# A change to a kernel

A Trainium2 kernel in raw Bass. Each change is traced through the code before it is run; then its result is given, and at the end why.

## The inputs

The reference program's inputs, by name, type and shape:

~~~text
L0_attn_x: float32 [4, 1024, 128]
L0_attn_Wq: float32 [6, 128, 128]
L0_attn_bq: float32 [6, 128]
L0_attn_Wk: float32 [6, 128, 128]
L0_attn_bk: float32 [6, 128]
L0_attn_Wv: float32 [6, 128, 128]
L0_attn_bv: float32 [6, 128]
L0_attn_Wo: float32 [6, 128, 128]
L0_attn_bo: float32 [6, 128]
L0_attn_omega: float32 [6, 8, 8]
L0_attn_g1: float32 [6, 128]
L0_attn_be1: float32 [6, 128]
L0_attn_W1: float32 [6, 128, 512]
L0_attn_bf1: float32 [6, 512]
L0_attn_W2: float32 [6, 512, 128]
L0_attn_bf2: float32 [6, 128]
L0_attn_g2: float32 [6, 128]
L0_attn_be2: float32 [6, 128]
L0_ffn_qweights: int32 [6, 128, 128]
L0_ffn_scales: float32 [6, 128, 8]
L0_ffn_biases: float32 [6, 128]
L0_ffn_lora_a: float32 [6, 32, 128]
L0_ffn_lora_b: float32 [6, 128, 32]
L0_ffn_ln_gamma: float32 [3, 128]
L0_ffn_ln_beta: float32 [3, 128]
~~~

## The kernel

This version passes the check below. Parts that the changes do not touch are left out, as marked.

~~~python
import concourse.bass as bass
from concourse import mybir
# ... lines 3 to 8 stand in the diff
LAYERS, HEADS, D, FF, DH, M2 = 6, 16, 128, 512, 8, 8
SEQ, NBLK, CH = 4, 8, 128
TOK = SEQ * CH
TASKS = LAYERS * NBLK
HT_ = HEADS // 2
SLOT = 16
# ... lines 15 to 20 stand in the diff
S_X = float(DH) ** -0.25
DEN = 8
RA = 3 * 128 + 2
RC = FF + FT
STEPS = [("T0", 5, "C"), ("T1", 6, "C"), ("QP", 7, "A"), ("KP", 5, "A"), ("AT", 6, "C"), ("LQ0", 7, "A"),
         ("LQ1", 5, "A"), ("WO", 6, "C"), ("LK0", 7, "A"), ("LK1", 5, "A"), ("VP", 6, "A"), ("HT", 7, "C"),
         ("W1_0", 5, "C"), ("XD", 6, "D"), ("W1_1", 7, "C"), ("W1_2", 5, "C"), ("W1_3", 6, "C"),
         ("W2", 7, "C"), ("KT0", 5, "A"), ("KT1", 6, "A")]
LAG = {"A": 1, "B": 0, "C": -1, "D": -2}
LIMIT = {"A": TASKS, "B": TASKS, "C": TASKS, "D": TASKS - NBLK + 3}
FIRST, LAST = -1, TASKS
# ... lines 32 to 35 left out
BANK = {s: b for s, b, _ in STEPS}
class It:
    def __init__(self, base, k=None):
        self.base, self.k = base, k
    def val(self, rate, off):
        v = rate * self.base + off
        return v if self.k is None else self.k * (2 * rate) + v
    def active(self, stage):
        return 0 <= self.base + LAG[stage] < LIMIT[stage]
    def par(self, stage):
        return (self.base + LAG[stage]) % 2
    def layer(self, stage):
        b = self.val(1, LAG[stage])
        return b // NBLK
# ... lines 50 to 52 left out
    def prev(self):
        return It(self.base - 1, self.k)
# ... lines 55 to 65 left out
def wait(eng, sem, value):
    if isinstance(value, int) and value <= 0:
        return
    eng.wait_ge(sem, value)
# ... lines 70 to 73 left out
def norm_of_step(it, back=0):
# ... lines 75 to 81 left out
        for par in range(2):
# ... lines 83 to 85 left out
def wait_apart(eng, sem, value, scratch):
    wait(eng, sem, value)
    eng.memset(scratch, 0.0)
def sandwich(nc, x, Wq, bq, Wk, bk, Wv, bv, Wo, bo, omega, g1, be1, W1, bf1, W2, bf2, g2, be2,
             qw, qscale, qbias, lora_a, lora_b, ln_g, ln_b, out):
    ctx = ExitStack()
    def sb(name, shape, dt=F32):
        return ctx.enter_context(nc.sbuf_tensor(name, shape, dt))
    def sem(name):
        return ctx.enter_context(nc.semaphore(name))
    with ctx:
        XT = sb("x_feat", [128, NBLK, TOK])
        XK = sb("x_tok", [128, NBLK, SEQ, D])
        WA = sb("w_rec_a", [128, LAYERS, RA])
# ... lines 100 to 113 stand in the diff
        IDN = sb("identity", [128, 128])
        TRI = sb("causal", [128, 128])
        BDM = sb("head_blocks", [128, 128])
        HM8 = sb("head_of_row", [128, HT_])
        PARM = sb("head_parity", [128, 2])
# ... lines 119 to 129 stand in the diff
        SF = sb("state_full", [128, SEQ, 2, 128])
        SK = sb("state_masked", [128, SEQ, 2, 128])
        MK = sb("keep_blocks", [128, 128])
        OS = sb("attn_num_den", [128, SEQ, 2, CH])
        DN = sb("den", [128, 2, 32])
        AK = sb("attn_tok", [128, SEQ, D])
        AF = sb("attn_feat", [128, TOK])
        R = sb("ln_in", [128, SEQ, D])
        N = sb("ln_out", [128, SEQ, D])
# ... lines 139 to 141 left out
        RS = sb("ln_rstd", [128, SEQ])
        NM = sb("ln_minus_mean", [128, SEQ])
# ... lines 144 to 150 stand in the diff
        CARRY = sb("wait_carrier", [128, 2])
        NMV = sb("norm_mean_var", [128, 2, SEQ, 2])
        NNM = sb("norm_minus_mean", [128, 2, SEQ])
        NVE = sb("norm_var_eps", [128, 2, SEQ])
        NRS = sb("norm_rstd", [128, 2, SEQ])
        NSH = sb("norm_shift", [128, 2, SEQ])
        P = ctx.enter_context(nc.psum_tensor("banks", [128, 8, 512], F32))
        def rows(table, l):
            return table[:, l, :].unsqueeze(1).to_broadcast([128, SEQ, D])
# ... lines 160 to 163 left out
        w_in = sem("w_in"); q_tables_in = sem("q_tables_in"); q_in = sem("q_in"); x0_in = sem("x0_in")
        consts = sem("consts"); zeroed = sem("zeroed")
# ... lines 166 to 180 left out
        l1_full = sem("first_product_full"); l1_added = sem("first_product_ready")
        gt_full = sem("normed_feat_full"); gelu_done = sem("gelu_ready"); l2_full = sem("second_product_full")
# ... lines 183 to 189 stand in the diff
        LBT = PQ[0:32, 0].rearrange("p a b -> p (a b)")[:, 0:NW * D].rearrange("p (w d) -> p w d", w=NW)
        QSC = XS[:, 0:8 * NW].rearrange("p (w g) -> p w g", w=NW)
# ... lines 192 to 198 stand in the diff
        NQ = [free[:, 3 + j].rearrange("p (s e) -> p s e", s=SEQ) for j in range(2)]
        HFQ = free[:, 5]
        GF = free[:, 6]
        filled = {b: sem(f"bank{b}_filled") for b in (5, 6, 7)}
        drained = {b: sem(f"bank{b}_drained") for b in (5, 6, 7)}
        scores_full = sem("scores_full")
        scores_masked = sem("scores_masked")
        av_done = sem("av_done")
        o_copied = sem("o_copied")
        state_full = sem("state_full")
# ... lines 209 to 215 stand in the diff
        den_step = sem("den_step")
        ln_in = sem("ln_in_ready")
# ... lines 218 to 226 left out
        ln_out = sem("ln_out_ready")
        h1b_ready = sem("h1b_ready")
# ... lines 229 to 234 stand in the diff
            n = fills(step, it)
            wait(eng, drained[BANK[step]], n - 1 if isinstance(n, int) else n + -1)
        def pipeline(eng, body):
            pairs(eng, FIRST, LOOP0, LOOPS, LAST, body)
        def v_dense(par, s, t):
            return VP[:, par, s, HT_ * t:HT_ * t + HT_, :].rearrange("p (a b) (q c) -> p a (b q) c", b=2, c=SLOT)[:, :, 0::3, :]
        def bank4(s):
            return P[:, 4, 256 * (s % 2):256 * (s % 2) + 256].rearrange("p (t i) -> p t i", t=2)
        with nc.Block() as block:
            @block.sync
            def _(sp):
                blocks = x.rearrange("s (p i) f -> p i s f", i=CH)
                sp.dma_start(XK[:, 0], blocks[0]).then_inc(x_first, 16)
                for s in range(SEQ):
                    sp.dma_start(XK[:, 1:, s, :], x_dram[s][:, 1:, :]).then_inc(x_rest, 16)
                sp.dma_start(BO[:, 0:LAYERS, :], bo.partition_broadcast(128)).then_inc(bo_in, 16)
                sp.dma_start(WV[:, :, :], Wv.rearrange("l d e -> d l e")).then_inc(wv_in, 16)
                sp.dma_start(BV[:, :, :], bv.partition_broadcast(128)).then_inc(wv_in, 16)
                sp.dma_start(WO[:, :, :], Wo.rearrange("l d e -> d l e")).then_inc(w_in, 16)
                sp.dma_start(WC[:, :, 0:FF], W1.rearrange("l d f -> d l f")).then_inc(w_in, 16)
                with nc.allow_non_contiguous_dma(reason="small tables by feature"):
                    for t in range(FT):
# ... lines 257 to 270 stand in the diff
                    full(sp, "QP", last_read)
                    full(sp, "KP", last_read)
# ... lines 273 to 280 stand in the diff
                sp.dma_start(QSC, qscale.rearrange("w o g -> o w g")).then_inc(q_in, 16)
                sp.dma_start(LA, lora_a.rearrange("w r d -> r w d")).then_inc(q_in, 16)
                sp.dma_start(LB, lora_b.rearrange("w o r -> o w r")).then_inc(q_in, 16)
                out_blocks = out.rearrange("s (p i) f -> p i s f", i=CH)
                for p in range(NBLK):
                    sp.wait_ge(out_ready, p + 1)
                    sp.dma_start(out_blocks[p], XK[:, p]).then_inc(stored, 16)
                sp.wait_ge(stored, 16 * NBLK)
            @block.tensor
            def _(pe):
                pe.wait_ge(consts, 4)
                def transpose_input(it):
                    wait(pe, n_out, it.val(1, NORM_IN + 1))
                    wait(pe, pre_xt, it.val(1, -1))
                    for s in range(SEQ):
                        ins = nc.tensor.transpose(P[:, it.base % 2, CH * s:CH * s + CH], XN[it.base % 2][:, s, :],
                                                  IDN[:, :])
                    ins.then_inc(pre_t, 1)
                pairs(pe, 0, 2, NBLK // 2 - 1, NBLK - 1, transpose_input)
                pe.wait_ge(pre_xt, NBLK)
# ... lines 301 to 319 stand in the diff
                    par = it.par("B")
                    o = bank4(s)
                    if s == 0:
                        emptied(pe, "VP", it.prev())
                        wait(pe, state_ready, it.val(2, 0))
                        wait(pe, state_added, it.val(2, 0))
                    if s == 2 and it.base < TASKS - 1:
# ... lines 327 to 333 left out
                    for sub in range(4):
                        for g in range(4):
                            t, h = sub // 2, 8 * (sub // 2) + 2 * g + sub % 2
                            ins = nc.tensor.matmul(o[32 * g:32 * g + 32, t, :], VP[:, par, s, h, :],
                                                   SM[:, s % 2, g, sub, :], start=False, stop=(sub % 2 == 1),
                                                   skip_group_check=True)
                    ins.then_inc(av_done, 1)
                def state(it, j):
                    par = it.par("B")
# ... lines 343 to 345 left out
                    for s in (2 * j, 2 * j + 1):
                        for t in range(2):
                            ins = nc.tensor.matmul(bank4(s)[:, t, :], KTK[:, s, t, :], v_dense(par, s, t),
                                                   start=True, stop=True, skip_group_check=True)
                    ins.then_inc(state_full, 1)
# ... lines 351 to 357 left out
                def logits(it, step, n):
                    claim(pe, step, it)
                    emptied(pe, "QP" if n < 2 else "KP", it)
                    fill(step, it, nc.tensor.matmul(P[:, BANK[step], :], CA[:, 256:384], QS[:, n, :],
                                                    start=True, stop=True))
                def transposes(it, step, srcs):
                    claim(pe, step, it)
                    for n, src in enumerate(srcs):
                        ins = nc.tensor.transpose(P[:, BANK[step], CH * n:CH * n + CH], src, IDN[:, :])
                    fill(step, it, ins)
# ... lines 368 to 375 stand in the diff
                    for w in range(NW):
                        ins = nc.tensor.transpose(P[0:32, w // 4, D * (w % 4):D * (w % 4) + D], LB[:, w, :], IDN[:, :])
                    ins.then_inc(lb_t, 1)
                def effective_weights():
                    pe.wait_ge(dq_step, 2)
                    pe.wait_ge(lb_sb, 2)
                    for w in range(NW):
                        dst = P[:, 2 + w // 4, D * (w % 4):D * (w % 4) + D]
                        nc.tensor.matmul(dst, QW[:, w, :], IDN[:, :], start=True, stop=False)
                        ins = nc.tensor.matmul(dst, LA[:, w, :], LBT[:, w, :], start=False, stop=True)
                    ins.then_inc(we_ps, 1)
                def layers(it):
                    A, B, C, Dd = (it.active(x) for x in "ABCD")
                    if it.base == 0:
                        pe.wait_ge(consts, ALL_CONSTS)
                    if it.base == 1:
                        pe.wait_ge(w_in, W_DMAS)
# ... lines 393 to 416 left out
                    if C:
                        claim(pe, "WO", it)
                        emptied(pe, "AT", it)
                        for s in range(SEQ):
                            ins = nc.tensor.matmul(P[:, BANK["WO"], CH * s:CH * s + CH], AF[:, CH * s:CH * s + CH],
# ... lines 422 to 435 left out
                    if A:
# ... lines 437 to 440 left out
                        for s in range(SEQ):
                            ins = nc.tensor.matmul(P[:, BANK["VP"], CH * s:CH * s + CH], XS[:, CH * s:CH * s + CH],
                                                   WV[:, it.layer("A"), :], start=True, stop=True)
                        fill("VP", it, ins)
                    if B:
                        scores(it, 2, 1)
                    if C:
                        wait(pe, ln_out, it.val(2, -1))
                        transposes(it, "HT", [H1[:, s, :] for s in range(SEQ)])
# ... lines 450 to 456 stand in the diff
                        transposes(it, "XD", [X2[:, s, :] for s in range(SEQ)])
                    if B and it.base < TASKS - 1:
                        state(it, 0)
                    if B:
                        scores(it, 3, 0)
                    if C:
                        first_product(it, 1)
                    if B:
                        scores(it, 3, 1)
                    if C:
                        first_product(it, 2)
                    if B:
                        attend(it, 2)
                    if C:
                        first_product(it, 3)
                    if B:
# ... lines 473 to 484 stand in the diff
                        state(it, 1)
                    if A:
                        emptied(pe, "LK0", it)
                        for j in range(2):
                            transposes(it, f"KT{j}", [PK[:, t, CH * s:CH * s + CH]
                                                      for s in (2 * j, 2 * j + 1) for t in range(2)])
                pipeline(pe, layers)
                def q_step(it):
                    if 0 <= it.base < STEPS_Q:
                        pe.wait_ge(ht_copied, it.val(1, 1))
                        wait(pe, l1_added, it.val(1, 0))
                        for s in range(SEQ):
                            ins = nc.tensor.matmul(P[:, 2, CH * s:CH * s + CH], HFQ[:, CH * s:CH * s + CH],
                                                   WE[:, it.val(1, 0) // NBLK * 2, :], start=True, stop=True)
                        ins.then_inc(l1_full, 1)
                    if it.base >= 2:
                        pe.wait_ge(n_out, norm_of_step(it, 2) + 1)
                        wait(pe, gelu_done, it.val(1, -2))
                        for s in range(SEQ):
                            ins = nc.tensor.transpose(P[:, 1, CH * s:CH * s + CH], NQ[it.base % 2][:, s, :], IDN[:, :])
                        ins.then_inc(gt_full, 1)
                    if it.base + 1 < STEPS_Q:
                        pe.wait_ge(hs_ready, it.val(1, 2))
                        wait(pe, ht_copied, it.val(1, 1))
                        for s in range(SEQ):
                            ins = nc.tensor.transpose(P[:, 0, CH * s:CH * s + CH], HS[:, s, :], IDN[:, :])
                        ins.then_inc(ht_full, 1)
                    if it.base >= 2:
                        pe.wait_ge(gelu_done, it.val(1, -1))
                        wait(pe, h_ready, it.val(1, NBLK - 2))
                        for s in range(SEQ):
                            ins = nc.tensor.matmul(P[:, 3, CH * s:CH * s + CH], GF[:, CH * s:CH * s + CH],
# ... lines 517 to 521 left out
            def _(act):
# ... lines 523 to 529 left out
                def norm(n, par, dst, src):
                    wait(act, n_shift, n + 1)
                    for s in range(SEQ):
                        ins = nc.scalar.activation(dst[:, s, :], src[:, s, :], ACT.Identity,
                                                   bias=NSH[:, par, s:s + 1], scale=NRS[:, par, s:s + 1])
# ... lines 535 to 540 left out
                def copy_out(it, step, dst, func=ACT.Copy, **kw):
                    full(act, step, it)
                    nc.scalar.activation(dst, P[:, BANK[step], :], func, **kw).then_inc(drained[BANK[step]], 1)
# ... lines 544 to 546 left out
                def lora_b_by_rank():
                    act.wait_ge(lb_t, 1)
                    for i, ws in enumerate((slice(0, 4), slice(4, NW))):
                        nc.scalar.activation(LBT[:, ws, :].rearrange("p w d -> p (w d)"),
                                             P[0:32, i, 0:D * (ws.stop - ws.start)], ACT.Copy).then_inc(lb_sb, 1)
                def effective_weights():
                    act.wait_ge(we_ps, 1)
                    for i, ws in enumerate((slice(0, 4), slice(4, NW))):
                        nc.scalar.activation(WE[:, ws, :].rearrange("p w d -> p (w d)"),
                                             P[:, 2 + i, 0:D * (ws.stop - ws.start)], ACT.Copy).then_inc(we_sb, 1)
                def lines_squares(it, step, n):
                    full(act, step, it)
                    src, col = P[:, BANK[step], :], 384 + n
                    for half in range(2):
                        hr = slice(64 * half, 64 * half + 64)
                        nc.scalar.activation(QS[0:64, 2 * n + half, :], src[hr, :], ACT.Identity,
                                             bias=CA[hr, col:col + 1], scale=S_X)
# ... lines 564 to 569 stand in the diff
                                         ACT.Copy).then_inc(o_copied, 1)
                def layers(it):
                    A, B, C, Dd = (it.active(x) for x in "ABCD")
                    if A:
                        lines_squares(it, "QP", 0)
                        lines_squares(it, "KP", 1)
                    if C:
                        copy_out(it, "AT", AF[:, :])
                    if it.base == TASKS:
                        lora_b_by_rank()
                    if A:
                        copy_out(it, "LQ0", PQ[:, it.par("A"), 0, :], ACT.Exp)
                        copy_out(it, "LQ1", PQ[:, it.par("A"), 1, :], ACT.Exp)
                    if C:
                        wait(act, ln_shift, it.val(1, 0))
                        wait(act, ln_out, it.val(2, -2))
                        for s in range(SEQ):
                            ins = nc.scalar.activation(N[:, s, :], R[:, s, :], ACT.Identity, bias=SHF[:, s:s + 1],
# ... lines 588 to 620 stand in the diff
                    if A:
                        for j in range(2):
                            copy_out(it, f"KT{j}", KTK[:, 2 * j:2 * j + 2].rearrange("p a b c -> p (a b c)"))
                act.wait_ge(om_step, 3)
                act.wait_ge(bias_done, 1)
                nc.scalar.activation(CA[:, :], WA[:, 0, :], ACT.Copy).then_inc(wa_ready, 1)
                pipeline(act, layers)
                def norm_step(it, back):
                    par = (it.base - back) % 2
                    wait(act, gt_full, it.val(1, -back - 1))
                    norm(norm_of_step(it, back), par, NQ[par], RQ[par])
                def q_step(it):
                    if it.base >= 2:
# ... lines 634 to 636 left out
                        nc.scalar.activation(GF[:, :], P[:, 1, :], ACT.Gelu, bias=QG[:, 1, bass.ds(blk, 1)],
                                             scale=QG[:, 0, bass.ds(blk, 1)]).then_inc(gelu_done, 1)
# ... lines 639 to 660 left out
            def _(dve):
# ... lines 662 to 713 left out
                def divide(it, j):
# ... lines 715 to 720 left out
                    nc.vector.tensor_tensor(AK[:, 2 * j:2 * j + 2, :].rearrange("p s (h d) -> p (s h) d", d=DH),
                                            t[:, :, 0:DH], DN[:, 1, :].unsqueeze(2).to_broadcast([128, 32, DH]),
                                            ALU.mult).then_inc(drained[BANK[f"T{j}"]], 1)
                def statistics(it, n):
                    for s in range(SEQ):
                        nc.vector.bn_stats(ST[:, s, :], R[:, s, :]).then_inc(ln_stats, 1)
                    wait_apart(dve, ln_stats, it.val(8, 4 * n - 8), CARRY[:, 0:1])
# ... lines 728 to 730 left out
                    nc.vector.tensor_scalar(VE[:, :], MV[:, :, 1], LN_EPS, None, ALU.add).then_inc(ln_var, 1)
                    if n == 1:
                        wait(dve, ln_shift, it.val(1, -1))
                        nc.vector.tensor_scalar(NM[:, :], MV[:, :, 0], -1.0, None, ALU.mult).then_inc(ln_nm, 1)
                def normalise(it):
                    wait(dve, ln_rstd, it.val(2, 0))
                    wait(dve, ln_out, it.val(2, -1))
                    for s in range(SEQ):
# ... lines 739 to 744 stand in the diff
                    m = it.val(1, 0)
                    sf = SF[:, 2 * j:2 * j + 2].rearrange("p a b c -> p (a b c)")
                    nc.vector.scalar_tensor_tensor(sf, sf, KEEP[:, bass.ds(m, 1)], P[:, 4, :],
                                                   ALU.mult, ALU.add).then_inc(state_added, 1)
                def values(it):
                    full(dve, "VP", it)
                    for s in range(SEQ):
                        dst = VP[:, it.par("A"), s].rearrange("p (a b) (q c) -> p a (b q) c", b=2, c=SLOT)
                        ins = nc.vector.tensor_tensor(
# ... lines 754 to 756 left out
                    ins.then_inc(drained[BANK["VP"]], 1)
                def residual(it, step, other):
                    full(dve, step, it)
                    nc.vector.tensor_tensor(R[:, :, :], P[:, BANK[step], :].rearrange("p (s e) -> p s e", s=SEQ),
                                            other, ALU.add).then_inc(drained[BANK[step]], 1)
# ... lines 762 to 780 left out
                def layers(it):
                    A, B, C, Dd = (it.active(x) for x in "ABCD")
                    if A:
                        emptied(dve, "XD", it.prev())
                        full(dve, "VP", it.prev())
                        nc.vector.tensor_copy(XS[:, :], XT[:, it.blk("A"), :]).then_inc(xs_ready, 1)
# ... lines 787 to 791 left out
                    if C:
                        wait(dve, xk_ready, it.val(1, -1))
                        residual(it, "WO", XK[:, it.blk("C")])
                        statistics(it, 1)
                        if it.base == TASKS:
                            dequantise()
                    if B:
# ... lines 799 to 801 left out
                            front(kind, p)
                    if A:
# ... lines 804 to 815 stand in the diff
                        statistics(it, 2)
                    if B and it.base < TASKS - 1:
                        add_state(it, 1)
                    if it.base == TASKS:
                        front(2, 6)
                    if C:
                        normalise(it)
                pipeline(dve, layers)
                def q_step(it):
# ... lines 825 to 828 left out
                    if 0 <= it.base < STEPS_Q:
# ... lines 830 to 833 left out
                        nc.vector.tensor_tensor(r[:, :, :], P[:, 2, :].rearrange("p (s e) -> p s e", s=SEQ),
                                                rows(QB, it.val(1, 0) // NBLK * 2), ALU.add).then_inc(l1_added, 1)
# ... lines 836 to 865 left out
            def _(pool):
# ... lines 867 to 895 left out
                pool.memset(TRI[:, :], 1.0).then_inc(consts, 1)
                pool.memset(BDM[:, :], 1.0).then_inc(consts, 1)
                pool.memset(PARM[:, :], 0.0).then_inc(consts, 1)
                pool.memset(KEEP[:, :], 1.0).then_inc(consts, 1)
# ... lines 900 to 902 left out
                for g in range(4):
                    for par in range(2):
                        h = 2 * g + par
                        pool.wait_ge(consts, 14 + 2 * g)
                        pool.tensor_tensor(PARM[:, par:par + 1], PARM[:, par:par + 1],
                                           BDM[:, SLOT * h:SLOT * h + 1], ALU.add).then_inc(consts, 1)
                select(TRI[:, :], ALU.is_ge, [[1, 128]], 0, -1, 0.0, 22)
                pool.memset(KEEP[:, 0:TASKS + 1:NBLK], 0.0).then_inc(consts, 1)
                pool.memset(BO[:, LAYERS, :], 0.0).then_inc(consts, 1)
                pool.wait_ge(zeroed, 3)
                for buf in range(2):
                    for s in range(SEQ):
                        for par in range(2):
# ... lines 916 to 932 stand in the diff
                    wait(pool, state_added, it.val(2, 1 + j))
                    wait(pool, keep_ready, it.val(1, 1))
                    nc.gpsimd.tensor_tensor(SK[:, 2 * j:2 * j + 2].rearrange("p a b c -> p (a b) c"),
                                            SF[:, 2 * j:2 * j + 2].rearrange("p a b c -> p (a b) c"),
                                            MK[:, :].unsqueeze(1).to_broadcast([128, 4, 128]),
                                            ALU.mult).then_inc(state_ready, 1)
                def layers(it):
                    A, B, C, Dd = (it.active(x) for x in "ABCD")
# ... lines 941 to 963 stand in the diff
                    if B and it.base < TASKS - 1:
                        nc.gpsimd.tensor_tensor(MK[:, :], BDM[:, :],
                                                KEEP[:, bass.ds(it.val(1, 1), 1)].to_broadcast([128, 128]),
                                                ALU.mult).then_inc(keep_ready, 1)
                        mask_state(it, 0)
                    if C:
                        rstd(it, 2)
                    if B and it.base < TASKS - 1:
                        mask_state(it, 1)
                    if it.base == TASKS:
                        norm_factors(norm_number(2, 6), norm_number(2, 6) % 2)
                    if C:
# ... lines 976 to 981 stand in the diff
                    nc.gpsimd.tensor_tensor(HB[:, it.val(1, 0) % 4], XK[:, it.val(1, 0) % NBLK],
                                            rows(QB, it.val(1, 0) // NBLK * 2 + 1), ALU.add).then_inc(hb_ready, 1)
                    norm_factors(norm_of_step(it), it.base % 2)
# ... lines 985 to 991 stand in the diff
                norm_factors(norm_number(2, 7), norm_number(2, 7) % 2)
                pairs(pool, 2, 2, (STEPS_Q - 4) // 2, STEPS_Q - 1, q_step)
# ... lines 994 to 1017 left out
~~~

## The check

Each version is built for the chip and then run in the instruction-level simulator with its race detector on. The run must end, and the outputs must be finite and agree with the reference within bounds. A version can fail by a data race, a semaphore race, a deadlock, NaN or inf, wrong values, a read of memory that it has not written, or a refusal by the build. The simulator fills memory that was never written with NaN and refuses most reads of bytes that still belong to an earlier tile.

## Change 1, to the kernel above

~~~diff
--- before.py
+++ after.py
@@ -3,6 +3,7 @@
 from contextlib import ExitStack
 import numpy as np
 F32 = mybir.dt.float32
+F32R = mybir.dt.float32r
 I32 = mybir.dt.int32
 ACT = mybir.ActivationFunctionType
 ALU = mybir.AluOpType
@@ -15,6 +16,7 @@
 FT = FF // 128
 ALL_CONSTS = 25 + 2 * SEQ * 2
 W_DMAS = 16 * (2 + 2 * 4 + 5)
+W_LAYER = 16 * (4 + 5)
 QBLK = 3
 LN_EPS = 1e-5
 DEN_EPS = 16 * 1e-6
@@ -100,14 +102,14 @@
         WC = sb("w_rec_c", [128, LAYERS, RC])
         WV = sb("w_v", [128, LAYERS, D])
         WO = sb("w_o", [128, LAYERS, D])
-        WD = sb("w_2", [128, LAYERS, FT, D])
+        WD = sb("w_2", [128, 2, FT, D])
         BV = sb("bv_rows", [128, LAYERS, D])
         BO = sb("bo_rows", [128, LAYERS + 1, D])
-        G1 = sb("g1_rows", [128, LAYERS, D])
-        BE1 = sb("be1_rows", [128, LAYERS, D])
-        BF2 = sb("bf2_rows", [128, LAYERS, D])
-        G2 = sb("g2_rows", [128, LAYERS, D])
-        BE2 = sb("be2_rows", [128, LAYERS, D])
+        G1 = sb("g1_rows", [128, 2, D])
+        BE1 = sb("be1_rows", [128, 2, D])
+        BF2 = sb("bf2_rows", [128, 2, D])
+        G2 = sb("g2_rows", [128, 2, D])
+        BE2 = sb("be2_rows", [128, 2, D])
         WE = sb("w_eff", [128, 2 * QBLK, D])
         QB = sb("q_bias_rows", [128, 2 * QBLK, D])
         QG = sb("q_gamma_beta", [128, 2, QBLK])
@@ -119,11 +121,16 @@
         KEEP = sb("keep_state", [128, TASKS + 1])
         NHALF = sb("minus_half", [128, SEQ])
         CA = sb("cur_a", [128, RA])
-        CC = sb("cur_c", [128, RC])
+        CCH = sb("cur_w1_hi", [128, FF], F32R)
+        CCL = sb("cur_w1_lo", [128, FF], F32R)
+        CB = sb("cur_bf1", [128, FT])
         XS = sb("x_feat_cur", [128, TOK])
         PQ = sb("phi_q", [128, 2, 2, TOK])
         PK = sb("phi_k", [128, 2, TOK])
-        KP = sb("phi_k_by_parity", [128, 2, 2, 2, TOK])
+        QEH = sb("phi_q_parity_hi", [128, SEQ, 2, 2, CH], F32R)
+        QEL = sb("phi_q_parity_lo", [128, SEQ, 2, 2, CH], F32R)
+        KH = sb("phi_k_hi", [128, 2, TOK], F32R)
+        KL = sb("phi_k_lo", [128, 2, TOK], F32R)
         KTK = sb("phi_k_tok", [128, SEQ, 2, 128])
         VP = sb("v_padded", [128, 2, SEQ, HEADS, 32])
         SM = sb("scores_masked", [128, 2, 4, 4, CH])
@@ -144,7 +151,8 @@
         SHF = sb("ln_shift", [128, SEQ])
         H1 = sb("h1_tok", [128, SEQ, D])
         H1B = sb("h1_bias_tok", [128, SEQ, D])
-        HF = sb("h1_feat", [128, TOK])
+        HFH = sb("h1_feat_hi", [128, TOK], F32R)
+        HFL = sb("h1_feat_lo", [128, TOK], F32R)
         Y = sb("ff_feat", [128, FT, TOK])
         QS = Y
         X2 = sb("x_tok_cur", [128, SEQ, D])
@@ -183,7 +191,7 @@
         out_ready = sem("out_ready"); stored = sem("stored")
         OMR = Y[0:64, 0, 0:LAYERS * M2].rearrange("p (l m) -> p l m", l=LAYERS)
         NW = 2 * QBLK
-        spare = KP[:, 0].rearrange("p a b c -> p (a b c)")
+        spare = VP[:, :, :, :, :].rearrange("p a b c d -> p (a b c d)")[:, 4 * TOK:]
         QI = spare[:, 0:NW * D].rearrange("p (w d) -> p w d", w=NW).bitcast(I32)
         QW = spare[:, NW * D:2 * NW * D].rearrange("p (w d) -> p w d", w=NW)
         LA = PK[0:32, :, :].rearrange("p a b -> p (a b)")[:, 0:NW * D].rearrange("p (w d) -> p w d", w=NW)
@@ -192,7 +200,7 @@
         LB = XS[:, 64:64 + 32 * NW].rearrange("p (w r) -> p w r", w=NW)
         XN = (X2, H1)
         X1 = XT[:, :, :].rearrange("p n (s e) -> p n s e", s=SEQ)
-        HB = KP[:, 1].rearrange("p a b (s e) -> p (a b) s e", s=SEQ)
+        HB = VP[:, 0].rearrange("p a b c -> p (a b c)").rearrange("p (n s e) -> p n s e", n=4, s=SEQ)
         free = SM[:, :, :, :, :].rearrange("p a b c d -> p (a b c d)").rearrange("p (n t) -> p n t", n=8)
         HS = free[:, 0].rearrange("p (s e) -> p s e", s=SEQ)
         RQ = [free[:, 1 + j].rearrange("p (s e) -> p s e", s=SEQ) for j in range(2)]
@@ -209,7 +217,10 @@
         state_added = sem("state_added")
         state_ready = sem("state_ready")
         keep_ready = sem("keep_ready")
-        kp_ready = sem("kp_ready")
+        qk_hi = sem("scores_operands_hi")
+        qk_lo = sem("scores_operands_lo")
+        hf_hi = sem("h1_feat_hi_ready")
+        wcl_ready = sem("w1_lo_ready")
         xs_ready = sem("xs_ready")
         wa_ready = sem("wa_ready")
         wc_ready = sem("wc_ready")
@@ -229,6 +240,8 @@
         xk_ready = sem("xk_ready")
         def full(eng, step, it):
             wait(eng, filled[BANK[step]], fills(step, it))
+        def layer_loaded(eng, it):
+            wait(eng, w_in, it.layer("C") * W_LAYER + (W_DMAS - W_LAYER))
         def emptied(eng, step, it):
             wait(eng, drained[BANK[step]], fills(step, it))
         def claim(eng, step, it):
@@ -257,14 +270,20 @@
                         sp.dma_start(WC[:, :, FF + t], bf1[:, 128 * t:128 * t + 128].rearrange("l f -> f l")) \
                             .then_inc(w_in, 16)
                 for t in range(FT):
-                    sp.dma_start(WD[:, :, t, :], W2[:, 128 * t:128 * t + 128, :].rearrange("l f d -> f l d")) \
+                    sp.dma_start(WD[:, :, t, :], W2[0:2, 128 * t:128 * t + 128, :].rearrange("l f d -> f l d")) \
                         .then_inc(w_in, 16)
                 for table, src in ((G1, g1), (BE1, be1), (BF2, bf2), (G2, g2), (BE2, be2)):
-                    sp.dma_start(table[:, :, :], src.partition_broadcast(128)).then_inc(w_in, 16)
+                    sp.dma_start(table[:, :, :], src[0:2].partition_broadcast(128)).then_inc(w_in, 16)
                 sp.dma_start(QB[:, :, :], qbias.partition_broadcast(128)).then_inc(q_tables_in, 16)
                 with nc.allow_non_contiguous_dma(reason="small tables by feature"):
                     sp.dma_start(QG[:, 0, :], ln_g.rearrange("l f -> f l")).then_inc(q_tables_in, 16)
                     sp.dma_start(QG[:, 1, :], ln_b.rearrange("l f -> f l")).then_inc(q_tables_in, 16)
+                for l in range(2, LAYERS):
+                    wait(sp, xk_ready, NBLK * (l - 1))
+                    for t in range(FT):
+                        sp.dma_start(WD[:, l % 2, t, :], W2[l, 128 * t:128 * t + 128, :]).then_inc(w_in, 16)
+                    for table, src in ((G1, g1), (BE1, be1), (BF2, bf2), (G2, g2), (BE2, be2)):
+                        sp.dma_start(table[:, l % 2, :], src[l].partition_broadcast(128)).then_inc(w_in, 16)
                 emptied(sp, "XD", It(LOOP0 + 2 * LOOPS - 1))
                 for p in range(NBLK):
                     last_read = It(TASKS - NBLK + p - 1)
@@ -273,8 +292,8 @@
                     wait(sp, xs_ready, TASKS - NBLK + p + 1)
                     wait(sp, x0_in, 16 * p)
                     sp.dma_start(X1[:, p], blocks[p]).then_inc(x0_in, 16)
-                wait(sp, scores_full, SEQ * (TASKS - 1))
-                wait(sp, kp_ready, 4 * TASKS)
+                wait(sp, av_done, SEQ * TASKS)
+                wait(sp, qk_lo, 3 * SEQ * TASKS)
                 full(sp, "KT1", It(TASKS - 2))
                 full(sp, "VP", It(TASKS - 2))
                 sp.dma_start(QI, qw.rearrange("w o d -> o w d")).then_inc(q_in, 16)
@@ -301,19 +320,17 @@
                 def fill(step, it, ins):
                     ins.then_inc(filled[BANK[step]], 1)
                 def scores(it, s, half):
-                    par = it.par("B")
-                    if s == 0 and half == 0:
-                        emptied(pe, "LQ1", it.prev())
-                        wait(pe, kp_ready, it.val(4, 4))
-                    for sub in (2 * half, 2 * half + 1):
+                    if half == 0:
+                        wait(pe, qk_lo, it.val(3 * SEQ, 3 * s + 3))
+                    for n, (key, query) in enumerate(((KH, QEH), (KH, QEL), (KL, QEH))):
                         for g in range(4):
-                            if sub == 0:
+                            if half == 0 and n == 0:
                                 wait(pe, scores_masked, it.val(16, 4 * (s - 1) + g + 1))
                             rg = slice(32 * g, 32 * g + 32)
-                            ins = nc.tensor.matmul(P[:, g, CH * sub:CH * sub + CH],
-                                                   KP[rg, par, sub // 2, sub % 2, CH * s:CH * s + CH],
-                                                   PQ[rg, par, sub // 2, CH * s:CH * s + CH],
-                                                   start=True, stop=True, skip_group_check=True)
+                            ins = nc.tensor.matmul(P[:, g, 2 * CH * half:2 * CH * half + 2 * CH],
+                                                   key[rg, half, CH * s:CH * s + CH],
+                                                   query[rg, s, half].rearrange("p a i -> p (a i)"),
+                                                   start=(n == 0), stop=(n == 2), skip_group_check=True)
                     if half == 1:
                         ins.then_inc(scores_full, 1)
                 def attend(it, s):
@@ -368,8 +385,10 @@
                 def first_product(it, f):
                     step = f"W1_{f}"
                     claim(pe, step, it)
-                    fill(step, it, nc.tensor.matmul(P[:, BANK[step], :], CC[:, 128 * f:128 * f + 128],
-                                                    HF[:, :], start=True, stop=True))
+                    for n, (w, h) in enumerate(((CCH, HFH), (CCH, HFL), (CCL, HFH))):
+                        ins = nc.tensor.matmul(P[:, BANK[step], :], w[:, 128 * f:128 * f + 128], h[:, :],
+                                               start=(n == 0), stop=(n == 2))
+                    fill(step, it, ins)
                 def lora_b_by_rank():
                     pe.wait_ge(q_in, 64)
                     pe.wait_ge(scores_masked, 16 * TASKS)
@@ -450,7 +469,7 @@
                     if B:
                         attend(it, 1)
                     if C:
-                        wait(pe, wc_ready, it.val(1, 0))
+                        wait(pe, wcl_ready, it.val(1, 0))
                         emptied(pe, "HT", it)
                         first_product(it, 0)
                     if Dd:
@@ -473,12 +492,13 @@
                         attend(it, 3)
                     if C:
                         claim(pe, "W2", it)
+                        layer_loaded(pe, it)
                         emptied(pe, "W1_2", it)
                         emptied(pe, "W1_3", it)
                         for s in range(SEQ):
                             for f in range(FT):
                                 ins = nc.tensor.matmul(P[:, BANK["W2"], CH * s:CH * s + CH],
-                                                       Y[:, f, CH * s:CH * s + CH], WD[:, it.layer("C"), f, :],
+                                                       Y[:, f, CH * s:CH * s + CH], WD[:, it.layer("C") % 2, f, :],
                                                        start=(f == 0), stop=(f == FT - 1))
                         fill("W2", it, ins)
                     if B and it.base < TASKS - 1:
@@ -564,6 +584,13 @@
                         ins = nc.scalar.activation(QS[64:128, 2 * n + half, :], src[hr, :], ACT.Square,
                                                    bias=CA[hr, col:col + 1], scale=S_X)
                     ins.then_inc(drained[BANK[step]], 1)
+                def operands_hi(it, s):
+                    wait(act, scores_full, it.val(4, s + 1))
+                    i = slice(CH * s, CH * s + CH)
+                    for par in range(2):
+                        nc.scalar.activation(QEH[:, s, :, par, :], PQ[:, it.par("A"), :, i], ACT.Identity,
+                                             scale=PARM[:, par:par + 1]).then_inc(qk_hi, 1)
+                    nc.scalar.activation(KH[:, :, i], PK[:, :, i], ACT.Copy).then_inc(qk_hi, 1)
                 def attn_copy(it, j):
                     wait(act, av_done, it.val(4, 2 * j + 2))
                     nc.scalar.activation(OS[:, 2 * j:2 * j + 2].rearrange("p a b c -> p (a b c)"), P[:, 4, :],
@@ -588,33 +615,46 @@
                                                        scale=RS[:, s:s + 1])
                         ins.then_inc(ln_norm1, 1)
                     if A:
-                        wait(act, kp_ready, it.val(4, 4))
+                        wait(act, qk_lo, it.val(3 * SEQ, 3 * SEQ))
                         copy_out(it, "LK0", PK[:, 0, :], ACT.Exp)
                         copy_out(it, "LK1", PK[:, 1, :], ACT.Exp)
                         if it.base + 2 < TASKS:
                             emptied(act, "KP", it)
                             nc.scalar.activation(CA[:, :], WA[:, it.val(1, 2) // NBLK, :], ACT.Copy) \
                                 .then_inc(wa_ready, 1)
+                        if it.base == FIRST:
+                            act.wait_ge(consts, ALL_CONSTS)
+                        emptied(act, "LK0", it)
+                        emptied(act, "LK1", it)
+                        operands_hi(it, 0)
+                        operands_hi(it, 1)
                     if it.base == TASKS:
                         effective_weights()
                     if C:
-                        copy_out(it, "HT", HF[:, :])
+                        full(act, "HT", it)
+                        nc.scalar.activation(HFH[:, :], P[:, BANK["HT"], :], ACT.Copy).then_inc(hf_hi, 1)
                     if B:
                         attn_copy(it, 0)
                     if C:
-                        copy_out(it, "W1_0", Y[:, 0, :], ACT.Relu, bias=CC[:, FF:FF + 1])
+                        copy_out(it, "W1_0", Y[:, 0, :], ACT.Relu, bias=CB[:, 0:1])
                     if Dd:
                         copy_out(it, "XD", XT[:, it.blk("D"), :])
+                    if A:
+                        operands_hi(it, 2)
                     if C:
                         for f in range(1, FT):
-                            copy_out(it, f"W1_{f}", Y[:, f, :], ACT.Relu, bias=CC[:, FF + f:FF + f + 1])
+                            copy_out(it, f"W1_{f}", Y[:, f, :], ACT.Relu, bias=CB[:, f:f + 1])
                     if B:
                         if it.base == 0:
                             act.wait_ge(w_in, W_DMAS)
                         emptied(act, "W1_2", it)
                         emptied(act, "W1_3", it)
-                        nc.scalar.activation(CC[:, :], WC[:, it.val(1, 0) // NBLK, :], ACT.Copy).then_inc(wc_ready, 1)
+                        l = it.val(1, 0) // NBLK
+                        nc.scalar.activation(CCH[:, :], WC[:, l, 0:FF], ACT.Copy).then_inc(wc_ready, 1)
+                        nc.scalar.activation(CB[:, :], WC[:, l, FF:RC], ACT.Copy).then_inc(wc_ready, 1)
                         attn_copy(it, 1)
+                    if A:
+                        operands_hi(it, 3)
                     for kind, m in ((2, it.base - 1), (1, it.base)):
                         for p in FRONT.get(m, ()):
                             front(kind, p)
@@ -739,6 +779,15 @@
                         ins = nc.vector.tensor_scalar(N[:, s, :], R[:, s, :], MV[:, s, 0:1], RS[:, s:s + 1],
                                                       ALU.subtract, ALU.mult)
                     ins.then_inc(ln_norm2, 1)
+                def operands_lo(it, s):
+                    wait(dve, qk_hi, it.val(3 * SEQ, 3 * SEQ + 3 * s + 3))
+                    i = slice(CH * s, CH * s + CH)
+                    for par in range(2):
+                        nc.vector.scalar_tensor_tensor(QEL[:, s, :, par, :], PQ[:, it.par("A"), :, i],
+                                                       PARM[:, par:par + 1], QEH[:, s, :, par, :].bitcast(F32),
+                                                       ALU.mult, ALU.subtract).then_inc(qk_lo, 1)
+                    nc.vector.tensor_tensor(KL[:, :, i], PK[:, :, i], KH[:, :, i].bitcast(F32), ALU.subtract) \
+                        .then_inc(qk_lo, 1)
                 def add_state(it, j):
                     wait(dve, state_full, it.val(2, 1 + j))
                     wait(dve, state_ready, it.val(2, j - 1))
@@ -804,12 +853,23 @@
                         if it.base == FIRST:
                             dve.wait_ge(wv_in, 32)
                         values(it)
+                    if C:
+                        full(dve, "HT", it)
+                        wait(dve, hf_hi, it.val(1, 0))
+                        nc.vector.tensor_tensor(HFL[:, :], P[:, BANK["HT"], :], HFH[:, :].bitcast(F32),
+                                                ALU.subtract).then_inc(drained[BANK["HT"]], 1)
                     if B:
                         mask(it, 2)
                     if B and it.base < TASKS - 1:
                         add_state(it, 0)
+                    if A:
+                        operands_lo(it, 0)
+                        operands_lo(it, 1)
                     if B:
                         mask(it, 3)
+                    if A:
+                        operands_lo(it, 2)
+                        operands_lo(it, 3)
                     if C:
                         wait(dve, h1b_ready, it.val(1, 0))
                         residual(it, "W2", H1B[:, :, :])
@@ -916,17 +976,15 @@
                             ones = VP[:, buf, s, par::2, SLOT * par + DEN]
                             pool.memset(ones, 1.0).then_inc(consts, 1)
                 pool.wait_ge(consts, ALL_CONSTS)
-                def place(dst, src, scale=1.0):
-                    return nc.gpsimd.tensor_scalar(dst, src, scale, 0.0, ALU.mult, ALU.add)
                 def rstd(it, n):
                     wait(pool, ln_var, it.val(2, n - 2))
                     nc.gpsimd.tensor_tensor(RS[:, :], VE[:, :], NHALF[:, 0:SEQ], ALU.pow).then_inc(ln_rstd, 1)
                 def affine(it, n, gain, shift, dst):
                     wait(pool, (ln_norm1, ln_norm2)[n - 1], it.val(1, 0))
-                    nc.gpsimd.tensor_tensor(N[:, :, :], N[:, :, :], rows(gain, it.layer("C")), ALU.mult) \
+                    nc.gpsimd.tensor_tensor(N[:, :, :], N[:, :, :], rows(gain, it.layer("C") % 2), ALU.mult) \
                         .then_inc(ln_gain, 1)
                     wait(pool, ln_gain, it.val(2, n - 2))
-                    nc.gpsimd.tensor_tensor(dst, N[:, :, :], rows(shift, it.layer("C")), ALU.add) \
+                    nc.gpsimd.tensor_tensor(dst, N[:, :, :], rows(shift, it.layer("C") % 2), ALU.add) \
                         .then_inc(ln_out, 1)
                     wait(pool, ln_out, it.val(2, n - 2))
                 def mask_state(it, j):
@@ -941,23 +999,15 @@
                     if it.base == 1:
                         pool.wait_ge(w_in, W_DMAS)
                     if C:
+                        layer_loaded(pool, it)
                         rstd(it, 1)
                         wait(pool, ln_nm, it.val(1, 0))
                         wait(pool, ln_norm1, it.val(1, -1))
                         wait(pool, ln_rstd, it.val(2, -1))
                         nc.gpsimd.tensor_tensor(SHF[:, :], NM[:, :], RS[:, :], ALU.mult).then_inc(ln_shift, 1)
                         affine(it, 1, G1, BE1, H1[:, :, :])
-                        nc.gpsimd.tensor_tensor(H1B[:, :, :], H1[:, :, :], rows(BF2, it.layer("C")), ALU.add) \
+                        nc.gpsimd.tensor_tensor(H1B[:, :, :], H1[:, :, :], rows(BF2, it.layer("C") % 2), ALU.add) \
                             .then_inc(h1b_ready, 1)
-                    if A:
-                        emptied(pool, "LK0", it)
-                        emptied(pool, "LK1", it)
-                        wait(pool, scores_full, it.val(4, 0))
-                        nc.gpsimd.tensor_tensor(CARRY[:, 1:2], NHALF[:, 0:1], NHALF[:, 1:2], ALU.mult)
-                        for t in range(2):
-                            for par in range(2):
-                                place(KP[:, it.par("A"), t, par, :], PK[:, t, :], PARM[:, par:par + 1]) \
-                                    .then_inc(kp_ready, 1)
                     for kind, m in ((2, it.base - 1), (1, it.base)):
                         for p in FRONT.get(m, ()):
                             norm_factors(norm_number(kind, p), norm_number(kind, p) % 2)
@@ -976,6 +1026,10 @@
                         affine(it, 2, G2, BE2, X2[:, :, :])
                         nc.gpsimd.tensor_tensor(XK[:, it.blk("C")], X2[:, :, :],
                                                 rows(BO, it.val(1, -1) // NBLK + 1), ALU.add).then_inc(xk_ready, 1)
+                    if B:
+                        wait(pool, wc_ready, it.val(2, 2))
+                        nc.gpsimd.tensor_tensor(CCL[:, :], WC[:, it.val(1, 0) // NBLK, 0:FF], CCH[:, :].bitcast(F32),
+                                                ALU.subtract).then_inc(wcl_ready, 1)
                 pipeline(pool, layers)
                 def q_step(it):
                     wait(pool, h_ready, it.val(1, 5) if it.base >= 2 else it.base + 1)
@@ -985,7 +1039,7 @@
                 def factors_h(it):
                     norm_factors(it.val(1, NORM_H), it.base % 2)
                 pool.wait_ge(q_tables_in, 48)
-                pool.wait_ge(scores_full, SEQ * TASKS)
+                pool.wait_ge(av_done, SEQ * TASKS)
                 q_step(It(0))
                 q_step(It(1))
                 norm_factors(norm_number(1, 7), norm_number(1, 7) % 2)
~~~

### Trace

1. Hunks in order.
- `F32R` and `W_LAYER = 16*(4+5)` = 144 are added.
- `WD` and `G1/BE1/BF2/G2/BE2` shrink from 6 layers to 2 slots.
- `CC` becomes `CCH/CCL/CB`. `KP` becomes `QEH/QEL/KH/KL`. `HF` becomes `HFH/HFL`.
- `spare` and `HB` move from `KP` to `VP`.
- Semaphores `qk_hi`, `qk_lo`, `hf_hi` and `wcl_ready` are new, and `kp_ready` goes. `layer_loaded` is new and waits on `w_in`.
- SP loads layers 0 and 1 first, then layers 2..5 gated by `xk_ready`. Its tail waits become `av_done` and `qk_lo`.
- PE `scores` and `first_product` take three terms. W2 indexes `layer % 2`.
- ACT gains `operands_hi`, `HFH`, `CCH` and `CB`. DVE gains `operands_lo` and `HFL`.
- Pool drops `place`, adds `layer_loaded` and `CCL`, and indexes `% 2`. Its q gate is now `av_done`.

2. Space per partition. `WD` gives −8192 and the five tables −10240. `CC` to its successors gives +2048, `KP` (16384) to 24576 gives +8192, and `HF` gives +2048. The net is −6144 bytes, so space closes.

3. Score operands.
- In iteration b, `operands_hi(it, s)` waits `scores_full >= 4b+s+1`, so chunk s of task b has been read before `QEH[:, s]` and `KH` are replaced. At b=-1 these values are at most 0 and are skipped.
- `operands_lo` waits `qk_hi >= 12b+12+3s+3`. At b=-1, s=0 that is 3, which is two `QEH` writes plus one `KH` write.
- PE waits `qk_lo >= 12b+3s+3`: 3 at b=0, s=0, and 576 at b=47, s=3.
- Does anything overwrite `PK` too early? ACT waits `qk_lo >= 12b+12` before `copy_out(it, "LK0", PK...)`, which is all of the preceding iterations. This closes.
- The removed `emptied(pe, "LQ1", it.prev())` is covered through `qk_lo`, `qk_hi` and ACT's `emptied(act, "LK1", it)`.

4. Score layout and PSUM. `query[rg, s, half]` is [32, 2, 128], giving 256 columns at `2*CH*half`. Column block `2*half+par` equals the old `sub`. Masking the query by parity instead of the key leaves the product over the 32 rows the same. Does `start` of half 1 break half 0? It clears the bank's bits, as the Trainium skill's PSUM page says, but half 0 has already issued its third term, and clearing leaves data alone. Each row group g keeps its own bank g, so row tiles do not meet in a bank. Closed.

5. `HT` drain. ACT reads bank 7 into `HFH` and increments `hf_hi`. DVE waits `hf_hi >= b`, which is 1 at b=1, reads the same bank, and increments `drained[7]`. The two reads are ordered. `first_product` follows `emptied(pe, "HT", it)`. The next `HFL` write follows the next HT fill, which PE issues after `first_product(3)`; matmuls complete in program order.

6. W1 halves.
- ACT makes two `wc_ready` increments per B. Pool waits `2b+2` and increments `wcl_ready`. PE in b+1 waits b+1, and at b=48 it waits 48, from B at 0..47.
- Could ACT replace `CCH` while Pool reads it? ACT's `emptied(act, "W1_3", it)` needs `first_product`, which waited on the previous `CCL`. `CCL` itself is written after the current W1_3 fill. `CB` is covered by the same chain. Closed.

7. Circular waits?
- ACT needs scores 0 and 1 before HT, scores 2 before W1_1 and scores 3 after W1_3.
- PE issues `scores(it, 2, 1)` before HT and `scores(it, 3, 1)` before `first_product(it, 2)`, while ACT's `W1_1` copy waits only for `scores(it, 2)` and `first_product(it, 1)`.
- DVE's `operands_lo(3)` waits on ACT after `attn_copy(it, 1)`, which needs `attend(3)`; `mask(3)` precedes it on DVE. Pool's `CCL` is last in its iteration. No cycle appears in the printed lines. Where scores 0 and 1 are issued is left out.

8. Reuse at the tail. `VP` holds 4096 words. `HB` takes the first 2048 and `spare` the last 2048, of which 1536 are used. Both gates are `av_done >= 192`, after the last attend. `PK` and `XS` are gated by `qk_lo >= 576` and the existing fills. `LBT` sits in parity 0 of `PQ`, last read by `attend` of task 46. Closed.

9. Slot reuse in `WD` and the tables. Layer l is loaded after `xk_ready >= 8(l-1)`. For l=2 that is 8, so layer 0's eight tasks have ended, including W2 and Pool's reads. For l=5 it is 32, so layer 3 has ended. The overwrite direction closes.

10. `w_in` values. Initial DMAs: WO 16, W1 16, bf1 64, WD 64, tables 80, total 240. `layer_loaded` waits 144·layer + 96: layer 0 gives 96, layer 1 gives 240, layer 2 gives 384, layer 5 gives 816. The counts match the totals. Layers 0 and 1 are safe because PE and Pool already wait 240 at base 1, before `xk_ready` can reach 8.

11. Is 384 met only by layer 2's nine DMAs?
- Layer 2's DMAs are issued after `xk_ready >= 8`. SP then waits only `wait(sp, xk_ready, NBLK * (l - 1))` = 16 for l=3 and issues nine more on the same `w_in`.
- Which instruction waits for layer 2's DMAs before `xk_ready` reaches 16? Tasks 8..15 are layer 1, and their `layer_loaded` waits 240. The first wait for 384 is at base 17, for task 16. `xk_ready` = 16 comes at the end of base 16.
- So nothing orders completion of layer 2's loads before issue of layer 3's, nor the base-17 waits before layer 3's increments.
- With one layer-2 load outstanding, `w_in` is at least 368, and the first layer-3 load's 16 makes 384. PE or Pool could then pass and read an unloaded part of slot 0.

12. Does the shared SP queue order them? The Trainium skill's DMA page says completion is not FIFO per issuing engine, and that two DMAs in flight on one semaphore let a later one's engine completions fill an earlier one's count. It gives queue order no standing as a substitute. The existing loop into `X1` does hold such a line, `wait(sp, x0_in, 16 * p)`, before each new increment. The new layer loop has no `w_in` wait. The same opening recurs at 528, 672 and 816, except that 816 has no later increments behind it.

13. Weighing. Spacing is wide, about eight iterations, so values would probably come out right in simulated time. The ordering is nevertheless absent on every schedule. The wait for 384 can be met by two different sets of increments, which a race detector working from ordering would report around the start of layer 2. A data race on `WD` slot 0 is the consequence and ranks behind it. Operand, space, deadlock and value suspicions closed as far as the printed lines reach. The forecast is a semaphore race on `w_in`.

Verdict before the run: it fails with a semaphore race (chance of passing: 27 in 100).

### Result

The version failed with a semaphore race.

~~~text
SemaphoreRace: SP (I-89) increments semaphore 106:w_in from 384 to 400 and is not ordered after Pool (I-7180)'s wait for it >= 384, which can be met by SP (I-79) (incremented it to 256), SP (I-80) (incremented it to 272), SP (I-81) (incremented it to 288), SP (I-82) (incremented it to 304), SP (I-83) (incremented it to 320), SP (I-84) (incremented it to 336), SP (I-85) (incremented it to 352), SP (I-86) (incremented it to 368), SP (I-87) (incremented it to 384) and also by SP (I-80) (incremented it to 272), SP (I-81) (incremented it to 288), SP (I-82) (incremented it to 304), SP (I-83) (incremented it to 320), SP (I-84) (incremented it to 336), SP (I-85) (incremented it to 352), SP (I-86) (incremented it to 368), SP (I-87) (incremented it to 384) and this update: on hardware the wait may pass after either.
~~~

## Trying a fix

Step 11 found this fault: SP's I-79 to I-87 are layer 2's nine loads, I-89 is layer 3's first, from 384 to 400, and Pool's I-7180 is `layer_loaded` for 384. SP must see each layer's total on `w_in` before issuing the next layer's loads.

~~~diff
--- before.py
+++ after.py
@@ -281,4 +281,5 @@
                 for l in range(2, LAYERS):
                     wait(sp, xk_ready, NBLK * (l - 1))
+                    wait(sp, w_in, W_DMAS + W_LAYER * (l - 2))
                     for t in range(FT):
                         sp.dma_start(WD[:, l % 2, t, :], W2[l, 128 * t:128 * t + 128, :]).then_inc(w_in, 16)
~~~

SP now waits for 240, 384, 528 and 672 before layers 2 to 5, so every uncounted increment follows all the increments that a reader's wait counts. Each total comes from loads already issued, so no new circular wait appears, and no space is used. The risk is a second fault hidden until now: the last iterations, the reuse of `VP` for `HB` and `spare`, or value bounds. The traced gates there close, so a pass is more likely. Chance of passing: 77 in 100.

The patched version passed the check.

The failing run's message shows that layer 3's loads needed this order; by the code the same holds for layers 4 and 5. Layer 2's loads already had it, since Pool waits for 240 at base 1 before `xk_ready` can reach 8. The patched version was not run on a chip. The patch cures the fault and gives up only the overlap of one layer's loads with the next. "SP must see each layer's total" is too narrow: order after the readers' waits would also serve. "Every uncounted increment follows" fails for layer 0's wait for 96, harmless because PE and Pool wait for 240 first.

## Why change 1 failed

The rule that decides the case: an increment that a wait did not count is safe when it is ordered after the wait, or after the increments that the wait counted. It races when it is ordered after neither, the waiter has not already waited for that much on the semaphore, and the wait can be met with it in place of a counted one.

Before the change each weight load was issued once and nothing raised `w_in` above 240, so a wait for 240 had one possible set.

A chip is exposed too: the Trainium skill's DMA page says a later DMA's increments can fill an earlier one's count on a shared semaphore. Wrong data would need a layer-2 load some eight iterations late; no run here shows that.

The trace in hindsight. The forecast was right, by the true cause, and step 11 decided it.

Step 7 says the `W1_1` copy "waits only for" scores 2 and the first product; on ACT it also stands behind `attn_copy(it, 0)` and the `HT`, `W1_0` and `XD` copies. Step 7 also left open where scores 0 and 1 are issued. The patched version, with these lines unchanged, passed, so no deadlock lies there.

To carry over. When a one-time load becomes a per-layer refill on one DMA semaphore, check that each new batch of increments is ordered after the previous batch's full count, or after every engine's first wait for that count, and not only after the old slot's last read.
